# A change to a kernel

A Trainium2 kernel in raw Bass. Each change is traced through the code before it is run; then its result is given, and at the end why.

## The inputs

From the reference program:

~~~python
kernel_name = 'mk_vit_tower_d4_tok_img256_r4_88068c'
~~~

The reference program's inputs, by name, type and shape:

~~~text
x: float32 [128, 64, 64, 1]
L0_tok_p_w: float32 [32, 3]
L0_tok_p_b: float32 [32]
L0_tok_fw: float32 [4, 2, 32, 32, 12, 12, 2]
L0_tok_w1_w: float32 [4, 32, 32]
L0_tok_w1_b: float32 [4, 32]
L0_tok_w2_w: float32 [4, 32, 32]
L0_tok_w2_b: float32 [4, 32]
L0_tok_q1_w: float32 [4, 32]
L0_tok_q1_b: float32 [4]
L0_tok_q2_w: float32 [1, 4]
L0_tok_q2_b: float32 [1]
L0_attn_q_weight: float32 [64, 64]
L0_ffn_gate_w: float32 [64, 8]
L0_ffn_gate_b: float32 [8]
L0_ffn_w1: float32 [8, 64, 256]
L0_ffn_b1: float32 [8, 256]
L0_ffn_w2: float32 [8, 256, 64]
L0_ffn_b2: float32 [8, 64]
L1_attn_wqv_w: float32 [1536, 64]
L1_attn_wqv_b: float32 [1536]
L1_attn_wk: float32 [8, 64]
L1_attn_fanin_w: float32 [64, 64]
L1_attn_fanin_b: float32 [64]
L1_ffn_router_w: float32 [8, 64]
L1_ffn_w1: float32 [8, 64, 64]
L1_ffn_b1: float32 [8, 64]
L1_ffn_w2: float32 [8, 64, 64]
L1_ffn_b2: float32 [8, 64]
L2_attn_Wqkv: float32 [192, 64]
L2_attn_ln1_g: float32 [64]
L2_attn_ln1_b: float32 [64]
L2_attn_W1: float32 [64, 64]
L2_attn_b1: float32 [64]
L2_attn_W2: float32 [64, 64]
L2_attn_b2: float32 [64]
L2_attn_ln2_g: float32 [64]
L2_attn_ln2_b: float32 [64]
L2_ffn_Wr: float32 [64, 8]
L2_ffn_br: float32 [8]
L2_ffn_W1: float32 [8, 64, 128]
L2_ffn_b1: float32 [8, 128]
L2_ffn_W2: float32 [8, 128, 64]
L2_ffn_b2: float32 [8, 64]
L2_ffn_gamma: float32 [64]
L2_ffn_beta: float32 [64]
L3_attn_w_norm1: float32 [64]
L3_attn_w_qkv: float32 [64, 192]
L3_attn_w_out: float32 [64, 64]
L3_attn_b_out: float32 [64]
L3_attn_w_norm2: float32 [64]
L3_ffn_W_gat: float32 [64, 16]
L3_ffn_att_src: float32 [4, 4]
L3_ffn_att_dst: float32 [4, 4]
L3_ffn_b_gat: float32 [16]
L3_ffn_ln_gamma: float32 [16]
L3_ffn_ln_beta: float32 [16]
L3_ffn_W1: float32 [4, 64, 128]
L3_ffn_b1: float32 [4, 128]
L3_ffn_W2: float32 [4, 128, 64]
L3_ffn_b2: float32 [4, 64]
L3_ffn_edge_index: int32 [2, 262144]
~~~

## The kernel

This version passes the check below. Parts that the changes do not touch are left out, as marked.

~~~python
import numpy as np
from contextlib import ExitStack, contextmanager
import concourse.bass as bass
from concourse import mybir
F32 = mybir.dt.float32
I32 = mybir.dt.int32
BF16 = mybir.dt.bfloat16
ALU = mybir.AluOpType
ACT = mybir.ActivationFunctionType
AX = mybir.AxisListType.X
P = 128
NB = 128
S = 64
D = 64
TILES = NB * S // P
IT = 16
# ... lines 17 to 19 left out
class Tower:
    def __init__(self, nc, ctx):
        self.nc = nc
        self.ctx = ctx
        self.bank = [ctx.enter_context(nc.psum_tensor(f"bank{i}", [P, 512], F32)) for i in range(8)]
        self.sems = {}
        self.const = {}
        self.built = {}
    def name_constants(self):
        c = self.const
        self.ident, self.ones, self.upto, self.before, self.iota = c["ident"], c["ones"], c["upto"], c["before"], c["iota"]
# ... lines 31 to 33 left out
    def sb(self, name, shape, dt=F32, ctx=None):
        n = self.built[name] = self.built.get(name, 0) + 1
        return (ctx or self.ctx).enter_context(self.nc.sbuf_tensor(name if n == 1 else f"{name}_{n}", list(shape), dt))
# ... lines 37 to 41 left out
    def stage(self, *names):
# ... lines 43 to 61 left out
LAYERS, CH, M1, M2 = 4, 32, 12, 12
KX, KYG, KQ = 2 * M1, 3, 4
GI = 32
IGROUPS = NB // GI
PAIRS = GI // 2
CHUNK = 8
CHUNKS = GI // CHUNK
CC = CH // 8
def fno_constants():
    n = np.arange(S)
    kx = np.concatenate([np.arange(M1), np.arange(-M1, 0)])
    ax = 2 * np.pi * np.outer(kx, n) / S
    c = {}
    s1 = np.zeros((KX, 2, 2, 2, S))
# ... lines 76 to 82 stand in the diff
    for kq in range(KQ):
        for kg in range(KYG):
            ky = 4 * kg + kq
            w = (1 if ky == 0 else 2) / 8
            ay = 2 * np.pi * ky * n / S
            for cc in range(4):
                s2[cc, kq, kg, 0, :, cc] = (w * np.cos(ay)).reshape(2, 32)
                s2[cc, kq, kg, 1, :, cc] = (-w * np.sin(ay)).reshape(2, 32)
                f1[cc, :, :, 0, kg, kq, cc] = (np.cos(ay) / 8).reshape(2, 32).T
# ... lines 92 to 98 stand in the diff
    for m in range(2):
        f2[m, :, 0, :, 0, m] = np.cos(ax).T / 8
        f2[m, :, 0, :, 1, m] = -np.sin(ax).T / 8
        f2[m, :, 1, :, 0, m] = np.sin(ax).T / 8
        f2[m, :, 1, :, 1, m] = np.cos(ax).T / 8
    c["from_x"] = f2.reshape(P, 2 * 96)
    lin = np.linspace(0.0, 1.0, S, dtype=np.float32).astype(np.float64)
    feats = [np.repeat(lin[:, None], S, 1), np.repeat(lin[None], S, 0), np.ones((S, S))]
    sp = np.zeros((4, KQ, KYG, KX, 2, GI))
    for f, v in enumerate(feats):
        ft = np.fft.rfft2(v, norm="ortho")
        for kq in range(KQ):
            for kg in range(KYG):
                col = ft[kx, 4 * kg + kq]
                sp[f + 1, kq, kg, :, 0] = col.real[:, None]
                sp[f + 1, kq, kg, :, 1] = col.imag[:, None]
    c["grid_spectrum"] = sp.reshape(16, KYG * KX * 2 * GI)
# ... lines 116 to 119 left out
def fno_layout(x, p_w, p_b, fw, w1_w, w1_b, w2_w, w2_b, q1_w, q1_b, q2_w, q2_b):
# ... lines 121 to 123 left out
    o["image_y"] = img.reshape(IGROUPS, GI, S, S).transpose(0, 3, 1, 2)
    lin = np.linspace(0.0, 1.0, S, dtype=f32)
    feat = np.ones((4, 2, 32, NB, S), f32)
    feat[0] = img.transpose(2, 0, 1).reshape(2, 32, NB, S)
    feat[1] = lin
    feat[2] = lin.reshape(2, 32, 1, 1)
    o["features"] = feat.reshape(4, 2, 32, IGROUPS, GI * S).transpose(3, 0, 2, 1, 4).reshape(IGROUPS, P, 2 * GI * S)
    p = np.concatenate([p_w, p_b[:, None]], 1).T
    lift = np.zeros((4, KQ, KQ, CH), f32)
    for k in range(KQ):
        lift[:, k, k] = p
    o["lift"] = lift.reshape(16, P)
    o["lift_rep"] = np.repeat(p.T[:, :, None], 32, 2).reshape(CH, P)
    w = fw.reshape(LAYERS, 2, CH, CH, M1, KYG, KQ, 2)
    o["modes"] = w.transpose(0, 6, 3, 5, 1, 4, 7, 2).reshape(LAYERS, P, KYG * KX * 2 * CH)
    bd = np.zeros((2, LAYERS, KQ, CH, KQ, CH), f32)
    for k in range(KQ):
        bd[0, :, k, :, k] = w1_w.transpose(0, 2, 1)
        bd[1, :, k, :, k] = w2_w.transpose(0, 2, 1)
    o["w1_blocks"] = bd[0].reshape(LAYERS, P, P)
    o["w2_blocks"] = bd[1].reshape(LAYERS, P, P)
    b1 = np.zeros((LAYERS, 4, 32, 8), f32)
    w2r = np.zeros((LAYERS, CH, 8, 4, 32), f32)
# ... lines 147 to 150 left out
    o["b1_rep"] = b1.reshape(LAYERS, P, 8)
# ... lines 152 to 161 left out
def fno_prelude(t, d, f):
    nc = t.nc
    NM = KYG * KX * 2
    NW = NM * CH // 512
    const = f.const
    with ExitStack() as ctx:
        sb = lambda name, shape: t.sb("fp_" + name, shape, ctx=ctx)
        raw = sb("raw", [P, 2, NM * CH])
        turned = sb("turned", [P, 2, NM * CH])
# ... lines 171 to 176 left out
        with t.stage("even_in", "odd_in", "small_in", "fold_done", "fold_turned", "s_done", "s_moved", "b_sum", "qb_done", "own", "even_kept", "odd_kept", "proj_kept", "proj_ready") as \
# ... lines 178 to 182 left out
            def _(sp):
# ... lines 184 to 192 left out
                for l in range(LAYERS):
                    sp.wait_ge(fold_turned, NW * (l + 1))
                    sp.dma_start(f.folded[l], turned[:, l % 2, :]).then_inc(kept[l % 2], 16)
# ... lines 196 to 221 left out
            def _(v):
# ... lines 223 to 226 left out
                c.link(v.tensor_scalar(f.head[:], const["eye32"][:], q2_rep[:, 0:1], None, ALU.mult))
                v.wait_ge(s_done, 1)
                c.link(v.tensor_copy(proj_s[:].rearrange("p l c o -> p (l c o)")[:, 0:32 * LAYERS + 4], t.bank[7][:, 0:32 * LAYERS + 4]))
                eye = const["eye32"][:].unsqueeze(1).broadcast_to([P, 4, 32])
# ... lines 231 to 237 left out
                for l in range(LAYERS):
                    if l >= 2:
                        v.wait_ge(kept[l % 2], 16 * (l // 2))
                    for n in range(NW):
                        i = l * NW + n
                        v.wait_ge(fold_done, i + 1)
                        for k in range(8):
                            last = v.transpose(turned[:, l % 2, n * 512 + k * 64:n * 512 + (k + 1) * 64], t.bank[i % 4][:, k * 64:(k + 1) * 64])
                        last.then_inc(fold_turned, 1)
class Fno:
    def __init__(self, t, ctx, d):
        sb = lambda name, shape: t.sb("f_" + name, shape, ctx=ctx)
        self.const = {k: sb(k, d[k].shape) for k in ("to_x", "to_y", "from_y", "from_y1", "from_x", "eye32", "lift", "q2_b_rep")}
        self.w2b = sb("w2b", [P, LAYERS, P])
        self.b1r = sb("b1r", [P, LAYERS, 8])
        self.b2e = sb("b2e", [CH, LAYERS])
# ... lines 254 to 256 left out
        dram = lambda name, shape: t.nc.dram_tensor(name, shape, F32, kind="Internal").ap()
        self.folded = dram("folded", [LAYERS, P, KYG * KX * 2 * CH])
        self.projections = dram("projections", [LAYERS, P, 8 * P])
        self.h = dram("tower_h", [P, TILES, D])
def fno(t, d, ranks):
    nc = t.nc
    UNITS = IGROUPS * LAYERS
    send_at = lambda k: FIRST_SEND + 11 * k // 2
    row_done_at = lambda part: next(n for n in range(ROW_CHUNK, UNITS * CHUNKS) if rank_items(n)[1] >= COLUMN_ITEMS + (2 + part) * ROW_BINS)
    NM = KYG * KX * 2
    NF = NM * GI // 512
    ORDER = [kg * 3 + k8 for k8 in range(3) for kg in range(3)]
    with ExitStack() as ctx:
        f = Fno(t, ctx, d)
        fno_prelude(t, d, f)
# ... lines 272 to 291 stand in the diff
        d0 = rr.rearrange("p a b -> p (a b)")[:, 0:PAIRS * 24].rearrange("p (b r k q) -> p b r k q", r=2, k=KYG, q=KQ)
        names = ["g_loaded", "x0_done", "x0_moved", "x1_done", "x1_moved", "lift_done", "lift_moved", "q0_done", "q0_moved",
                 "staged", "wm_ready", "proj_in", "x_done", "x_moved", "t_done", "t_moved", "a_done", "a_moved", "y_done", "r_done", "used", "q_added",
                 "f_moved", "e_done", "e_moved", "w_done", "spec_added", "own", "relu_done", "o_done", "o_moved", "h_sent", "rows_even", "rows_odd", "counted", "summed", "based", "placed", "place_out", "scattered", "nodes_in", "nodes_used", "row_placed", "row_out"]
        names += [f"pool_column{n}" for n in range(HD_SENDS)]
        with t.stage(*names) as (block, g_loaded, x0_done, x0_moved, x1_done, x1_moved, lift_done, lift_moved, q0_done, q0_moved,
                                 staged, wm_ready, proj_in, x_done, x_moved, t_done, t_moved, a_done, a_moved, y_done, r_done, used, q_added,
                                 f_moved, e_done, e_moved, w_done, spec_added, own, relu_done, o_done, o_moved, h_sent, rows_even, rows_odd, counted, summed, based, placed, place_out, scattered, nodes_in, nodes_used, row_placed, row_out, *sent):
            rows_in = (rows_even, rows_odd)
            last_of = lambda u: u % LAYERS == LAYERS - 1
            inner = lambda u: u // LAYERS * (LAYERS - 1) + min(u % LAYERS, LAYERS - 1)
            yi = lambda u, ch, cg: (u * CHUNKS + ch) * 8 + cg
            fi = lambda u, ch, cg: (inner(u) * CHUNKS + ch) * 8 + cg
            ei = lambda u, ch, b: (inner(u) * CHUNKS + ch) * 4 + b
            @block.sync
            def _(sp):
                def group_in(gi):
                    if gi >= 1:
                        sp.wait_ge(a_done, 32 * LAYERS * gi)
                    sp.dma_start(xi, d["image_y"][gi].rearrange("y b x -> y (b x)")).then_inc(g_loaded, 16)
                    sp.dma_start(x16, d["grid_spectrum"]).then_inc(g_loaded, 16)
                    sp.dma_start(feat, d["features"][gi]).then_inc(g_loaded, 16)
                def weights_in(u):
                    if u >= 1:
                        sp.wait_ge(wm_ready, 6 * u)
                    sp.dma_start(stage[:].rearrange("p a b c e -> p (a b c e)"), f.folded[u % LAYERS]).then_inc(staged, 16)
# ... lines 318 to 321 left out
                def rows(part):
# ... lines 323 to 326 left out
                    sp.dma_start(ranks.rows[:, part % 2], ranks.edges[:, part * QC:(part + 1) * QC, :]).then_inc(rows_in[part % 2], 16)
# ... lines 328 to 330 left out
                def nodes(part):
# ... lines 332 to 336 left out
                    sp.dma_start(ranks.rows[:, 0], ranks.by_column[:, part * QC:(part + 1) * QC, :]).then_inc(nodes_in, 16)
# ... lines 338 to 342 left out
                def h_out(gi):
                    sp.wait_ge(o_moved, 2 * (gi + 1))
                    sp.dma_start(f.h[:, gi * PAIRS:(gi + 1) * PAIRS, :], hq).then_inc(h_sent, 16)
# ... lines 346 to 391 left out
            def _(pe):
                def prologue(gi):
                    pe.wait_ge(g_loaded, 48 * (gi + 1))
                    if gi >= 1:
                        pe.wait_ge(o_moved, 2 * gi)
                    for b in range(PAIRS):
                        last = pe.matmul(t.bank[0][:, b * 24:(b + 1) * 24], xi[:, b * P:(b + 1) * P], const["from_y1"][:], start=True, stop=True)
                    last.then_inc(x0_done, 1)
                    for n in range(8):
                        i = gi * 8 + n
                        if n >= 2:
                            pe.wait_ge(q0_moved, i - 1)
                        elif gi >= 1:
                            pe.wait_ge(q0_moved, gi * 8)
                        pe.matmul(t.bank[6 + n % 2][:, :], f.proj0[:], feat[:, n * 512:(n + 1) * 512], start=True, stop=True).then_inc(q0_done, 1)
                    pe.wait_ge(x0_moved, gi + 1)
                    for b in range(PAIRS):
                        i = gi * PAIRS + b
                        if b >= 2:
                            pe.wait_ge(x1_moved, i - 1)
                        for k in range(KYG):
                            for r in range(2):
                                last = pe.matmul(t.bank[1 + b % 2][0:4, k * 96:(k + 1) * 96], d0[:, b, r, k, :], const["from_x"][:, r * 96:(r + 1) * 96], start=(r == 0), stop=(r == 1))
                        last.then_inc(x1_done, 1)
                    pe.wait_ge(x1_moved, (gi + 1) * PAIRS)
                    for pos in range(NF):
                        n = ORDER[pos]
                        i = gi * NF + pos
# ... lines 420 to 464 stand in the diff
                        i = (u * CHUNKS + ch) * CHUNK + b
# ... lines 466 to 472 stand in the diff
                    if cg == 0:
                        pe.wait_ge(proj_in, 16 * (u + 1))
                        n = u * CHUNKS + ch
                        if n > 0:
                            pe.wait_ge(q_added, n)
                        for m, bins, at in ((1, P, OFFSET_CHUNK), (2, ROW_BINS, ROW_OFFSET)):
                            if n == at:
                                pe.wait_ge(counted, m)
# ... lines 481 to 485 left out
                    if not last_of(u):
# ... lines 487 to 491 left out
                        for b in range(4):
                            for hf in range(2):
                                last = pe.matmul(t.bank[6 + cg % 2][:, b * 96:(b + 1) * 96], rr[:, cg % 2 * 2 + hf, b * P:(b + 1) * P], const["from_y"][:, hf * 96:(hf + 1) * 96], start=(hf == 0), stop=(hf == 1))
                    last.then_inc(used, 1)
                def to_y(u, ch):
                    pe.wait_ge(a_moved, (u * CHUNKS + ch + 1) * CHUNK)
                    for cg in range(8):
# ... lines 499 to 501 left out
                        for hf in range(2):
                            last = pe.matmul(t.bank[cg % 2 * 2 + hf][:, :], const["to_y"][:, hf * P:(hf + 1) * P], aa[:, cg, :], start=True, stop=True)
# ... lines 504 to 507 left out
                def from_x(u, ch):
                    pe.wait_ge(f_moved, fi(u, ch, 7) + 1)
                    for b in range(4):
# ... lines 511 to 513 left out
                        for k in range(KYG):
                            for r in range(2):
                                last = pe.matmul(t.bank[6 + b % 2][:, k * 96:(k + 1) * 96], dd[:, b, r, k, :], const["from_x"][:, r * 96:(r + 1) * 96], start=(r == 0), stop=(r == 1))
                        last.then_inc(e_done, 1)
                def blend(u):
                    pe.wait_ge(e_moved, ei(u, 3, 3) + 1)
                    pe.wait_ge(q_added, (u + 1) * CHUNKS)
                    for pos in range(NF):
                        n = ORDER[pos]
                        if pos >= 4:
                            pe.wait_ge(spec_added, inner(u) * NF + pos - 3)
                        pe.matmul(t.bank[4 + pos % 4][:, :], f.w2b[:, u % LAYERS, :], fb[:, n * 512:(n + 1) * 512], start=True, stop=True).then_inc(w_done, 1)
                def head(gi):
                    pe.wait_ge(relu_done, 2 * (gi + 1))
                    for n in range(2):
                        for b in range(8):
                            for hf in range(2):
                                last = pe.matmul(t.bank[n][:, b * D + hf * 32:b * D + hf * 32 + 32], qa[:, hf, (8 * n + b) * P:(8 * n + b + 1) * P], f.head[:], start=True, stop=True)
                        last.then_inc(o_done, 1)
# ... lines 533 to 541 stand in the diff
                        if ch + 1 < CHUNKS:
                            to_x(u, ch + 1)
                        if not last_of(u):
                            from_x(u, ch)
                    if last_of(u):
                        head(u // LAYERS)
                    else:
                        blend(u)
            @block.scalar
            def _(act):
                def expand(u, k4):
                    if k4 == 0:
                        act.wait_ge(staged, 16 * (u + 1))
                        if u >= 1:
# ... lines 556 to 563 stand in the diff
                    for n in range(8):
                        i = gi * 8 + n
                        act.wait_ge(q0_done, i + 1)
                        act.activation(qa[:].rearrange("p a b -> p (a b)")[:, n * 512:(n + 1) * 512], t.bank[6 + n % 2][:, :], ACT.Copy).then_inc(q0_moved, 1)
                    for b in range(PAIRS):
                        act.wait_ge(x1_done, gi * PAIRS + b + 1)
                        dst = x16[0:4, :].rearrange("p (k m b) -> p k m b", k=KYG, b=GI)[:, :, :, 2 * b:2 * b + 2]
                        act.activation(dst, t.bank[1 + b % 2][0:4, 0:288].rearrange("p (k m b) -> p k m b", k=KYG, b=2), ACT.Copy).then_inc(x1_moved, 1)
                    for pos in range(NF):
# ... lines 573 to 597 stand in the diff
                    dst = dd.rearrange("p b r k m -> p b (r k m)").rearrange("p b (f c) -> p b f c", c=CH)[:, :, :, n0:n0 + 4]
                    act.activation(dst, t.bank[6 + cg % 2][:, 0:384].rearrange("p (b f c) -> p b f c", b=4, c=4), ACT.Copy).then_inc(f_moved, 1)
                def rectified(u, ch):
                    for cg in range(8):
                        i = yi(u, ch, cg)
                        act.wait_ge(y_done, i + 1)
                        if i >= 2:
                            act.wait_ge(used, i - 1)
# ... lines 606 to 612 left out
                def in_modes(u, ch):
                    for b in range(4):
                        act.wait_ge(e_done, ei(u, ch, b) + 1)
                        i0 = ch * CHUNK + 2 * b
                        dst = fb.rearrange("p (k m b) -> p k m b", k=KYG, b=GI)[:, :, :, i0:i0 + 2]
                        act.activation(dst, t.bank[6 + b % 2][:, 0:288].rearrange("p (k m b) -> p k m b", k=KYG, b=2), ACT.Copy).then_inc(e_moved, 1)
                def head(gi):
                    act.wait_ge(q_added, CHUNKS * LAYERS * (gi + 1))
                    for hf in range(2):
                        act.activation(qa[:, hf, :], qa[:, hf, :], ACT.Relu, bias=f.qb[:, 0:1]).then_inc(relu_done, 1)
                    for n in range(2):
                        act.wait_ge(o_done, 2 * gi + n + 1)
                        act.activation(hq[:, n * 8:(n + 1) * 8, :], t.bank[n][:, :].rearrange("p (k d) -> p k d", d=D), ACT.Identity, bias=const["q2_b_rep"][:, 0:1]).then_inc(o_moved, 1)
                for u in range(UNITS):
                    if u % LAYERS == 0:
# ... lines 628 to 639 stand in the diff
                        if ch + 1 < CHUNKS:
                            in_x(u, ch + 1)
                        if not last_of(u):
                            in_modes(u, ch)
                    if last_of(u):
                        head(u // LAYERS)
            @block.vector
            def _(v):
                c = Chain(v, own)
                def rank_part(n):
# ... lines 650 to 659 left out
                    lo, hi = rank_items(n)
                    for item in range(lo, hi):
# ... lines 662 to 672 left out
                for u in range(UNITS):
                    gi = u // LAYERS
                    for ch in range(CHUNKS):
                        rank_part(u * CHUNKS + ch)
                        if u % LAYERS == 0 and ch == 0:
                            v.wait_ge(q0_moved, 8 * (gi + 1))
# ... lines 679 to 683 left out
                    if not last_of(u):
                        for pos in range(NF):
                            n = ORDER[pos]
                            s = spec_f[:, n * 512:(n + 1) * 512]
                            v.wait_ge(w_done, inner(u) * NF + pos + 1)
                            add = v.tensor_tensor(s, s, t.bank[4 + pos % 4][:, :], ALU.add)
                            if pos == 0:
                                c.link(add)
                                dc = spec[0:CH, 0, 0, 0, :]
                                add = v.tensor_scalar(dc, dc, f.b2e[:, u % LAYERS:u % LAYERS + 1], None, ALU.add)
                            add.then_inc(spec_added, 1)
        return f.h
def norm_stage(t, src, dst, eps, centre=True, gain=None, shift=None, add_src=False):
# ... lines 697 to 726 left out
def turn_stage(t, src, dst):
    nc = t.nc
    with t.stage("turned", "moved") as (block, turned, moved):
        G = src.shape[1] // GT
        @block.tensor
        def _(pe):
            for g in range(G):
# ... lines 734 to 737 left out
                last.then_inc(turned, 1)
        @block.scalar
        def _(act):
            for g in range(G):
                act.wait_ge(turned, g + 1)
                act.activation(dst[0:D, g * 512:(g + 1) * 512], t.bank[g % 2][0:D, :], ACT.Copy).then_inc(moved, 1)
# ... lines 744 to 977 left out
def experts(t, name, make_gate, E, F, act_fn, w1, b1, w2, b2, base, finish, gain=None, shift=None, beside=None):
# ... lines 979 to 982 left out
    wide = 2 * pair // per
    steps = E // wide
    HR = 6
    half = P // pair
    with ExitStack() as ctx:
        sb = lambda n, shape: t.sb(f"{name}_{n}", shape, ctx=ctx)
# ... lines 989 to 1002 left out
        with t.stage(*names, *gate_sems, "f_loaded", "pool_first0", "pool_first1") as (block, own, centred, squared, var_ready, std_ready, x_ready, xt_turned, xt_moved, l_done, gates_ready,
# ... lines 1004 to 1022 left out
            def _(pe):
# ... lines 1024 to 1051 left out
                def first(n):
# ... lines 1053 to 1099 left out
            def _(act):
# ... lines 1101 to 1109 left out
                for i in range(CK):
                    squares(i)
                    root(i)
                    for j in range(4 * i, 4 * i + 4):
                        act.wait_ge(xt_turned, j + 1)
                        act.activation(xt[:, j * 512:(j + 1) * 512], t.bank[j % 2][:, :], ACT.Copy).then_inc(xt_moved, 1)
                gate.scalar(act)
                for n in range(GS * steps):
                    g, s = n // steps, n % steps
                    if s == 0 and (g == 0 or g + 1 < GS):
                        for gg in ([0, 1] if g == 0 else [g + 1]):
# ... lines 1121 to 1123 left out
                            act.activation(gate_t[0:E, gg % 2, :], gt_bank[0:E, :], ACT.Copy).then_inc(gt_moved, 1)
# ... lines 1125 to 1138 left out
            def _(v):
# ... lines 1140 to 1188 left out
                def guard_out(i):
                    hi = t.h[:, i * IT:(i + 1) * IT, :]
                    ai, lo, to = acc[:, i * IT:(i + 1) * IT, :], x[:, :, 0, :], sq[:]
# ... lines 1192 to 1239 left out
def dense_stage(t, src_t, w, dst, width, base=None, K=D + 1):
    per = 512 // width if width > D else GT
    IT = dst.shape[1]
# ... lines 1243 to 1428 left out
def l1_attention(t, wq, wk, wvf, wvb, fan, fan_b, by_row):
# ... lines 1430 to 1432 left out
    with ExitStack() as ctx:
        sb = lambda name, shape: t.sb("a1_" + name, shape, ctx=ctx)
# ... lines 1435 to 1449 left out
        at = sb("at", [P, 2, 4, P])
# ... lines 1451 to 1464 left out
        with t.stage(*names) as (block, own, centred, squared, var_ready, std_ready, x_ready, xt_turned, xt_moved,
# ... lines 1466 to 1535 left out
            def _(act):
                def turned_in(g, j):
# ... lines 1538 to 1541 left out
                    now = slice(4 * j, 4 * j + 4)
# ... lines 1543 to 1562 left out
                def exp1(k):
                    act.wait_ge(sum_done, I16 * (k + 1))
                    act.activation(ex[:], sums[k % 2][:, :], ACT.Exp, scale=-0.125).then_inc(ex_done, 1)
# ... lines 1566 to 1568 left out
                def exp2(k):
# ... lines 1570 to 1572 left out
                    act.activation(a[:, k % 2].rearrange("p h s -> p (h s)"), sums[k % 2][:, :], ACT.Exp, scale=-0.125).then_inc(a_done, 1)
# ... lines 1574 to 1580 left out
                def backs(k):
                    act.wait_ge(vb_done, k + 1)
                    act.activation(vb[:, k % 2].rearrange("p m c w -> p (m c w)"), any_b[:, :], ACT.Copy).then_inc(vb_moved, 1)
# ... lines 1584 to 1591 left out
                def outs(k):
# ... lines 1593 to 1595 left out
                    act.activation(ot[:, k // GP % 2, k % GP, :], out_b[:, k % 2 * S:k % 2 * S + S], ACT.Copy).then_inc(o_moved, 1)
                def gate(g):
# ... lines 1598 to 1600 left out
                    act.activation(sg[:], ot[:, g % 2], ACT.Sigmoid, scale=1.702).then_inc(sg_done, 1)
# ... lines 1602 to 1633 left out
            def _(pe):
# ... lines 1635 to 1670 left out
                def add_log(k):
                    pe.wait_ge(ln_done, k + 1)
                    pe.matmul(sums[k % 2][:, :], t.eight[:, :], ln[:], start=False, stop=True, skip_group_check=True).then_inc(add_done, 1)
# ... lines 1674 to 1683 left out
                def turn(k):
                    pe.wait_ge(a_done, k + 1)
                    if k >= 1:
                        pe.wait_ge(at_moved, k)
                    for n in range(4):
                        last = pe.transpose(turn_b[:, n * P:(n + 1) * P], a[:, k % 2, 2 * n:2 * n + 2, :].rearrange("p e s -> p (e s)"), t.ident[:, :])
                    last.then_inc(turn_done, 1)
# ... lines 1691 to 1748 left out
ROWS = LISTED // RUN
HD, EX = 4, 4
# ... lines 1751 to 1755 left out
class Scatter:
    def __init__(self, t, ctx, name, n, place, edges, dst):
        self.n, self.place, self.edges, self.dst = n, place, edges, dst
        self.idx = t.sb(name + "_idx", [P, n], I32, ctx=ctx)
        self.rows = t.sb(name + "_rows", [P, n, 2], I32, ctx=ctx)
    def fetch(self, sp, step, loaded):
        sp.dma_start(self.idx[:], self.place[:, bass.ds(step * self.n, self.n)]).then_inc(loaded, 16)
        sp.dma_start(self.rows[:], self.edges[:, bass.ds(step * self.n, self.n), :]).then_inc(loaded, 16)
    def fetch_all(self, sp, loaded):
        sp.dma_start(self.idx[:], self.place).then_inc(loaded, 16)
        sp.dma_start(self.rows[:], self.edges).then_inc(loaded, 16)
        sp.wait_ge(loaded, 32)
    def send_some(self, p, first, count, sent):
        for k in range(first, first + count):
            p.indirect_dma_start(out=self.dst, out_offset=bass.IndirectOffsetOnAxis(ap=self.idx[:, k:k + 1], axis=0),
                                 in_=self.rows[:, k, :], in_offset=None).then_inc(sent, 16)
    def send(self, p, sent):
        for k in range(self.n):
            p.indirect_dma_start(out=self.dst, out_offset=bass.IndirectOffsetOnAxis(ap=self.idx[:, k:k + 1], axis=0),
                                 in_=self.rows[:, k, :], in_offset=None).then_inc(sent, 16)
# ... lines 1776 to 1778 left out
STEP_COLS = 44
PART_STEPS = QC // STEP_COLS
# ... lines 1781 to 1788 left out
def rank_items(n):
    first = (46, 22, 22, 22, 16)
# ... lines 1791 to 1798 left out
    lo = start + sum(per[m % 4] for m in range(origin, n))
    return min(lo, end), min(lo + per[n % 4], end)
class EdgeRank:
    def __init__(self, t, ctx, d):
        sb = lambda name, shape, dt=F32: t.sb("r_" + name, shape, dt, ctx=ctx)
# ... lines 1804 to 1806 left out
        self.edges, self.dst = d["listed"], d["sorted1"]
# ... lines 1808 to 1815 left out
        self.rows = sb("rows", [P, 2, QC, 2], I32)
# ... lines 1817 to 1837 left out
    def send(self, p, k, lo, hi, sent):
        for j in range(lo, hi):
            at = k % PART_STEPS * STEP_COLS + j
            p.indirect_dma_start(out=self.dst, out_offset=bass.IndirectOffsetOnAxis(ap=self.pos[:, k // PART_STEPS, at:at + 1], axis=0),
                                 in_=self.rows[:, k // PART_STEPS % 2, at, :], in_offset=None).then_inc(sent, 16)
def clamp_edges(t, d, rank):
    with ExitStack() as ctx:
        sb = lambda name, shape, dt=F32: t.sb("s_" + name, shape, dt, ctx=ctx)
# ... lines 1846 to 1876 left out
def find_starts(t, d, start):
    with ExitStack() as ctx:
        where = t.sb("s_where", [P, TILES], I32, ctx=ctx)
        with t.stage("pool_sent", "f_loaded", "sent") as (block, gathered, loaded, sent):
            @block.gpsimd
            def _(p):
                p.wait_ge(loaded, 16)
                for k in range(TILES):
                    p.indirect_dma_start(out=start[:, 0, k:k + 1], out_offset=None, in_=d["place2"],
                                         in_offset=bass.IndirectOffsetOnAxis(ap=where[:, k:k + 1], axis=0)).then_inc(gathered, 16)
# ... lines 1887 to 1895 left out
def graph_attention(t, d, start, wg, att_src, att_dst, b_gat, gamma, beta, scores):
    nc = t.nc
    NEG = -1e30
    with ExitStack() as outer:
        tails = t.sb("g_tails", [P, CHUNKS_E, 3, 20], ctx=outer)
        with ExitStack() as ctx:
# ... lines 1902 to 1915 left out
            with nc.Fori(0, STEPS) as it:
# ... lines 1917 to 1919 left out
                with t.stage("sent") as (block, sent):
                    @block.sync
                    def _(sp):
                        sp.dma_start(d["table"].rearrange("(i k p) f -> i p k f", p=P, k=IT)[bass.ds(it, 1)].squeeze(0), tab[:]).then_inc(sent, 16)
# ... lines 1924 to 1926 left out
            first = sb("first", [P, 2], I32)
# ... lines 1928 to 1944 left out
            def chunk(fetched, now):
                with t.stage("f_loaded", "own", "staged", "pool_gathered", "em", "ee_ready", "st_ready", "sent") as (block, loaded, own, staged, gathered, em, ee_ready, st_ready, sent):
                    if fetched is not None:
                        c_in, k_in = fetched
                        @block.gpsimd
                        def _(p):
                            p.wait_ge(staged, 1)
                            p.indirect_dma_start(out=g0[:, k_in, :], out_offset=None, in_=d["table"], in_offset=bass.IndirectOffsetOnAxis(ap=first[:, k_in:k_in + 1], axis=0)).then_inc(gathered, 16)
                            for j in range(RUN):
                                p.indirect_dma_start(out=g[:, k_in, j, :], out_offset=None, in_=d["table"], in_offset=bass.IndirectOffsetOnAxis(ap=idx[:, k_in, j:j + 1], axis=0)).then_inc(gathered, 16)
                            p.wait_ge(gathered, 16 * (RUN + 1))
                    @block.sync
                    def _(sp):
# ... lines 1958 to 1962 left out
                        if now is not None:
                            sp.wait_ge(st_ready, 1)
                            sp.dma_start(d["states"].rearrange("(c p j) f -> c p (j f)", p=P, j=RUN)[bass.ds(now[0], 1)].squeeze(0), st[:].rearrange("p j h f -> p (j h f)")).then_inc(sent, 16)
                            sp.wait_ge(sent, 16)
                    @block.vector
                    def _(v):
                        c = Chain(v, own)
                        if fetched is not None:
# ... lines 1971 to 1975 left out
                            v.tensor_copy(first[:, k_in:k_in + 1], begin[:]).then_inc(staged, 1)
# ... lines 1977 to 2029 left out
        with ExitStack() as ctx:
# ... lines 2031 to 2036 left out
            back = sb("back", [20, 2, ROWS])
            with t.stage("turned", "moved") as (block, turned, moved):
                @block.tensor
                def _(pe):
                    for n in range(CHUNKS_E):
# ... lines 2042 to 2045 left out
                        last.then_inc(turned, 1)
                @block.vector
                def _(v):
                    for n in range(CHUNKS_E):
                        v.wait_ge(turned, n + 1)
# ... lines 2051 to 2072 left out
            with t.stage("turned", "moved", "own", "sent") as (block, turned, moved, own, sent):
                @block.tensor
                def _(pe):
                    for n in range(CHUNKS_E):
# ... lines 2077 to 2080 left out
                        last.then_inc(turned, 1)
                @block.vector
                def _(v):
                    c = Chain(v, own)
                    for n in range(CHUNKS_E):
                        v.wait_ge(turned, n + 1)
# ... lines 2087 to 2100 left out
        with ExitStack() as ctx:
# ... lines 2102 to 2112 left out
            s1 = sb("s1", [P, TILES])
            s2 = sb("s2", [P, TILES])
            with t.stage("own", "staged", "pool_gathered", "diffs", "exped", "var_ready", "std_ready") as (block, own, staged, gathered, diffs, exped, var_ready, std_ready):
                @block.gpsimd
                def _(p):
                    p.wait_ge(staged, 1)
                    for k in range(TILES):
                        p.indirect_dma_start(out=se[:, k].rearrange("p h f -> p (h f)"), out_offset=None, in_=d["states"], in_offset=bass.IndirectOffsetOnAxis(ap=end[:, k:k + 1], axis=0)).then_inc(gathered, 16)
                        p.indirect_dma_start(out=sc[:, k].rearrange("p h f -> p (h f)"), out_offset=None, in_=d["carries"], in_offset=bass.IndirectOffsetOnAxis(ap=row[:, 1, k:k + 1], axis=0)).then_inc(gathered, 16)
                    p.wait_ge(gathered, 32 * TILES)
                @block.scalar
                def _(act):
# ... lines 2125 to 2128 left out
                    act.activation(s2[:], s2[:], ACT.Sqrt).then_inc(std_ready, 1)
                @block.vector
                def _(v):
# ... lines 2132 to 2162 left out
                    wide = lambda q: q.unsqueeze(1).broadcast_to([P, TILES, HD * EX])
# ... lines 2164 to 2169 left out
                    v.tensor_scalar(s2[:], s2[:], 1.0 / 16, 1e-5, ALU.mult, ALU.add).then_inc(var_ready, 1)
# ... lines 2171 to 2199 left out
def rows(v):
# ... lines 2201 to 2302 left out
def kernel(**inputs):
# ... lines 2304 to 2314 left out
    const = dram("c_", shape_constants())
# ... lines 2316 to 2322 left out
~~~

## The check

Each version is built for the chip and then run in the instruction-level simulator with its race detector on. The run must end, and the outputs must be finite and agree with the reference within bounds. A version can fail by a data race, a semaphore race, a deadlock, NaN or inf, wrong values, a read of memory that it has not written, or a refusal by the build. The simulator fills memory that was never written with NaN and refuses most reads of bytes that still belong to an earlier tile.

## Change 1, to the kernel above

~~~diff
--- before.py
+++ after.py
@@ -76,7 +76,8 @@
     for g in range(2):
         s1[:, 0, g, g] = np.cos(ax) / 8
         s1[:, 1, g, g] = -np.sin(ax) / 8
-    c["to_x"] = s1.reshape(KX * 4, 2 * S)
+    back = np.stack([-s1.reshape(KX, 2, 2, 2 * S)[:, 1], s1.reshape(KX, 2, 2, 2 * S)[:, 0]], 1)
+    c["to_x"] = np.concatenate([s1.reshape(KX * 4, 2 * S), back.reshape(KX * 4, 2 * S)], 1)
     s2 = np.zeros((4, KQ, KYG, 2, 2, 4, 32))
     f1 = np.zeros((4, 32, 2, 2, KYG, KQ, 4))
     fx = np.zeros((S, 2, KYG, KQ))
@@ -92,7 +93,8 @@
                 f1[cc, :, :, 1, kg, kq, cc] = (-np.sin(ay) / 8).reshape(2, 32).T
             fx[:, 0, kg, kq] = np.cos(ay) / 8
             fx[:, 1, kg, kq] = -np.sin(ay) / 8
-    c["to_y"] = s2.reshape(96, 2 * P)
+    s2 = s2.reshape(48, 2, 2 * P).transpose(1, 0, 2)
+    c["to_y"] = np.concatenate([s2[0], np.zeros((16, 2 * P)), s2[1]], 0)
     c["from_y"] = f1.reshape(P, 2 * 96)
     c["from_y1"] = fx.reshape(S, 24)
     f2 = np.zeros((2, S, 2, KX, 2, 2))
@@ -272,20 +274,20 @@
         const = f.const
         sb = lambda name, shape, dt=F32: t.sb("f_" + name, shape, dt, ctx=ctx)
         spec = sb("spec", [P, KYG, KX, 2, GI])
-        bb = sb("bb", [P, GI, 4, 96])
+        bb = sb("bb", [P, GI * 4 * 48])
         qa = sb("qa", [P, 2, GI * S])
         space = sb("space", [P, 15360])
         stage = sb("stage", [P, KYG, KX, 2, CH])
         proj = sb("proj", [P, 8, 4, 32])
-        wm = space[:, 0:9216].rearrange("p (a b c e) -> p a b c e", a=KYG, b=KX, c=4)
-        vv = space[:, 9216:15360].rearrange("p (a b c e) -> p a b c e", a=2, b=2, c=16)
-        aa = space[0:96, 0:4096].rearrange("p (c n) -> p c n", c=8)
+        wm = space[:, 0:6912].rearrange("p (a b c e) -> p a b c e", a=KYG, b=KX, c=3)
+        vv = space[:, 9216:15360].rearrange("p (q o m) -> p q o m", q=KQ, o=16)
+        aa = space[0:112, 0:4096].rearrange("p (c n) -> p c n", c=8)
         rr = space[:, 4096:6144].rearrange("p (k n) -> p k n", k=4)
         dd = space[:, 6144:9216].rearrange("p (b r k m) -> p b r k m", b=4, r=2, k=KYG)
         fb = space[:, 9216:13824]
         hq = space[:, 13824:14848].rearrange("p (k d) -> p k d", d=D)
         spec_f = spec[:].rearrange("p a b c e -> p (a b c e)")
-        flat = bb[:].rearrange("p a b c -> p (a b c)")
+        flat = bb[:]
         xi = flat[0:S, 0:GI * S]
         feat = flat[:, GI * S:3 * GI * S]
         x16 = fb[0:16, :]
@@ -420,45 +422,41 @@
                         if pos >= 3:
                             pe.wait_ge(lift_moved, i - 2)
                         pe.matmul(t.bank[3 + pos % 3][:, :], const["lift"][:], x16[:, n * 512:(n + 1) * 512], start=True, stop=True).then_inc(lift_done, 1)
-                def mix(u, half):
+                def mix(u):
                     gi, l = u // LAYERS, u % LAYERS
                     for k4 in range(KX // 4):
-                        i = u * 12 + half * 6 + k4
-                        if half == 0:
-                            pe.wait_ge(wm_ready, 6 * u + k4 + 1)
-                            if l == 0:
-                                pe.wait_ge(lift_moved, gi * NF + 3 * (k4 // 2) + 3 if k4 >= 2 else gi * NF + NF)
-                            else:
-                                pe.wait_ge(spec_added, inner(u - 1) * NF + 3 * (k4 // 2) + 3)
+                        i = u * 6 + k4
+                        pe.wait_ge(wm_ready, 6 * u + k4 + 1)
+                        if l == 0:
+                            pe.wait_ge(lift_moved, gi * NF + 3 * (k4 // 2) + 3 if k4 >= 2 else gi * NF + NF)
+                        else:
+                            pe.wait_ge(spec_added, inner(u - 1) * NF + 3 * (k4 // 2) + 3)
                         if i >= 2:
                             pe.wait_ge(x_moved, i - 1)
                         for j in range(4):
                             kx = k4 * 4 + j
                             for r in range(2):
                                 for kg in range(KYG):
-                                    for q in range(2):
-                                        kq = 2 * half + q
+                                    for kq in range(KQ):
                                         rows = slice(32 * kq, 32 * kq + 32)
-                                        out = t.bank[2 * (k4 % 2) + q][32 * kg:32 * kg + 32, :].rearrange("p (r o m) -> p r m o", r=2, m=16)[:, :, 4 * j:4 * j + 4, :]
+                                        out = t.bank[kq][32 * kg:32 * kg + 32, k4 % 2 * 256:k4 % 2 * 256 + 256].rearrange("p (o m) -> p m o", m=16)[:, 4 * j:4 * j + 4, :]
                                         w = wm[rows, kg, kx].rearrange("p a o -> p (a o)")
                                         lo = (1 - r) * CH
-                                        first = w[:, lo:lo + 2 * CH]
-                                        rhs = bass.AP(first.tensor, first.offset, [list(first.ap[0]), [CH, 2], [16, 4], [1, 16]])
-                                        last = pe.matmul(out, spec[rows, kg, kx, r, :], rhs, start=(r == 0), stop=(r == 1), skip_group_check=True)
+                                        last = pe.matmul(out, spec[rows, kg, kx, r, :], w[:, lo:lo + 2 * CH], start=(r == 0), stop=(r == 1), skip_group_check=True)
                         last.then_inc(x_done, 1)
-                def turn(u, half):
-                    pe.wait_ge(x_moved, u * 12 + half * 6 + 6)
+                def turn(u):
+                    pe.wait_ge(x_moved, 6 * u + 6)
                     for n in range(16):
-                        q, rot, c2 = n // 8, n // 4 % 2, n % 4
-                        i = u * 32 + half * 16 + n
+                        kq, c2 = n // 4, n % 4
+                        i = u * 16 + n
                         if i >= 4:
                             pe.wait_ge(t_moved, i - 3)
                         for c1 in range(4):
-                            last = pe.transpose(t.bank[4 + n % 4][0:96, c1 * 96:(c1 + 1) * 96], vv[0:96, q, rot, c2 * 4 + c1, :], t.ident[0:96, 0:96])
+                            last = pe.transpose(t.bank[4 + n % 4][0:96, c1 * 96:(c1 + 1) * 96], vv[0:96, kq, c2 * 4 + c1, :], t.ident[0:96, 0:96])
                         last.then_inc(t_done, 1)
                 def to_x(u, ch):
                     if ch == 0:
-                        pe.wait_ge(t_moved, 32 * (u + 1))
+                        pe.wait_ge(t_moved, 16 * (u + 1))
                     else:
                         pe.wait_ge(r_done, yi(u, ch - 1, 6) + 1)
                     for b in range(CHUNK):
@@ -466,7 +464,10 @@
                         if i >= 2:
                             pe.wait_ge(a_moved, i - 1)
                         for c2 in range(4):
-                            last = pe.matmul(t.bank[b % 2][0:96, c2 * P:(c2 + 1) * P], bb[0:96, ch * CHUNK + b, c2, :], const["to_x"][:], start=True, stop=True)
+                            at = ((ch * CHUNK + b) * 4 + c2) * 48
+                            wide = min(64, GI * 4 * 48 - at)
+                            pe.matmul(t.bank[b % 2][0:wide, c2 * P:(c2 + 1) * P], bb[0:96, at:at + wide], const["to_x"][:, 0:P], start=True, stop=True, skip_group_check=True)
+                            last = pe.matmul(t.bank[b % 2][64:112, c2 * P:(c2 + 1) * P], bb[0:96, at:at + 48], const["to_x"][:, P:2 * P], start=True, stop=True, skip_group_check=True)
                         last.then_inc(a_done, 1)
                 def use(u, ch, cg):
                     pe.wait_ge(r_done, yi(u, ch, cg) + 1)
@@ -533,9 +534,8 @@
                 for u in range(UNITS):
                     if u % LAYERS == 0:
                         prologue(u // LAYERS)
-                    for half in range(2):
-                        mix(u, half)
-                        turn(u, half)
+                    mix(u)
+                    turn(u)
                     to_x(u, 0)
                     for ch in range(CHUNKS):
                         to_y(u, ch)
@@ -556,8 +556,7 @@
                             act.wait_ge(used, 32 * u)
                     now = slice(4 * k4, 4 * k4 + 4)
                     act.activation(wm[:, :, now, 1:3, :].rearrange("p a b c e -> p a b (c e)"), stage[:, :, now].rearrange("p a b c e -> p a b (c e)"), ACT.Copy)
-                    act.activation(wm[:, :, now, 0, :], stage[:, :, now, 1, :], ACT.Copy, scale=-1.0)
-                    act.activation(wm[:, :, now, 3, :], stage[:, :, now, 0, :], ACT.Copy, scale=-1.0).then_inc(wm_ready, 1)
+                    act.activation(wm[:, :, now, 0, :], stage[:, :, now, 1, :], ACT.Copy, scale=-1.0).then_inc(wm_ready, 1)
                 def prologue(gi):
                     act.wait_ge(x0_done, gi + 1)
                     act.activation(d0.rearrange("p b r k q -> p (b r k q)"), t.bank[0][:, 0:PAIRS * 24], ACT.Copy).then_inc(x0_moved, 1)
@@ -573,25 +572,23 @@
                         n = ORDER[pos]
                         act.wait_ge(lift_done, gi * NF + pos + 1)
                         act.activation(spec_f[:, n * 512:(n + 1) * 512], t.bank[3 + pos % 3][:, :], ACT.Copy).then_inc(lift_moved, 1)
-                def mixed(u, half, k4):
-                    act.wait_ge(x_done, u * 12 + half * 6 + k4 + 1)
-                    if half == 0 and k4 == 0 and u % LAYERS == 0 and u >= 1:
+                def mixed(u, k4):
+                    act.wait_ge(x_done, u * 6 + k4 + 1)
+                    if k4 == 0 and u % LAYERS == 0 and u >= 1:
                         act.wait_ge(h_sent, 16 * (u // LAYERS))
-                    for q in range(2):
-                        dst = vv[0:96, q].rearrange("p r o m -> p (r o) m")[:, :, k4 * 16:(k4 + 1) * 16]
-                        last = act.activation(dst, t.bank[2 * (k4 % 2) + q][0:96, :].rearrange("p (c m) -> p c m", m=16), ACT.Copy)
+                    for kq in range(KQ):
+                        last = act.activation(vv[0:96, kq, :, k4 * 16:(k4 + 1) * 16], t.bank[kq][0:96, k4 % 2 * 256:k4 % 2 * 256 + 256].rearrange("p (o m) -> p o m", m=16), ACT.Copy)
                     last.then_inc(x_moved, 1)
-                def turned(u, half):
+                def turned(u):
                     for n in range(16):
-                        q, rot, c2 = n // 8, n // 4 % 2, n % 4
-                        kq = 2 * half + q
-                        act.wait_ge(t_done, u * 32 + half * 16 + n + 1)
-                        dst = bb[0:96, :, c2, :].rearrange("p b (c k g r) -> p k r c g b", c=4, k=KQ, g=KYG)[:, kq, rot]
+                        kq, c2 = n // 4, n % 4
+                        act.wait_ge(t_done, u * 16 + n + 1)
+                        dst = bb[0:96, :].rearrange("p (b e c k g) -> p e k c g b", b=GI, e=4, c=4, k=KQ, g=KYG)[:, c2, kq]
                         act.activation(dst, t.bank[4 + n % 4][0:96, 0:384].rearrange("p (c g b) -> p c g b", c=4, g=KYG), ACT.Copy).then_inc(t_moved, 1)
                 def in_x(u, ch):
                     for b in range(CHUNK):
                         act.wait_ge(a_done, (u * CHUNKS + ch) * CHUNK + b + 1)
-                        act.activation(aa[:, :, b * S:(b + 1) * S], t.bank[b % 2][0:96, :].rearrange("p (c x) -> p c x", x=S), ACT.Copy).then_inc(a_moved, 1)
+                        act.activation(aa[:, :, b * S:(b + 1) * S], t.bank[b % 2][0:112, :].rearrange("p (c x) -> p c x", x=S), ACT.Copy).then_inc(a_moved, 1)
                 def spread(u, ch, cg):
                     act.wait_ge(used, yi(u, ch, cg) + 1)
                     n0 = channel(cg, 0)
@@ -628,12 +625,11 @@
                         prologue(u // LAYERS)
                     for k4 in range(4):
                         expand(u, k4)
-                    for half in range(2):
-                        for k4 in range(KX // 4):
-                            mixed(u, half, k4)
-                            if half == 0 and k4 < 2:
-                                expand(u, 4 + k4)
-                        turned(u, half)
+                    for k4 in range(KX // 4):
+                        mixed(u, k4)
+                        if k4 < 2:
+                            expand(u, 4 + k4)
+                    turned(u)
                     in_x(u, 0)
                     for ch in range(CHUNKS):
                         rectified(u, ch)
~~~

### Trace

1. Hunks in order.
- Constants: `to_x` grows from [96,128] to [96,256] through `back`; `to_y` becomes 48 + 16 zero + 48 = 112 rows by 256.
- Buffers: `bb` is [P,6144]; `wm` has c=3 in `space` 0:6912; `vv` is (q o m) at 9216:15360; `aa` has 112 partitions.
- PE `mix`/`turn`: no halves. Banks 0 to 3 are indexed by `kq` with half-bank columns; `x_done`/`x_moved` count 6 per u, `t_done`/`t_moved` 16 per u.
- PE `to_x`: two matmuls per c2, into partitions 0:wide and 64:112.
- ACT `expand` loses one copy; `mixed`, `turned`, `in_x` and both driver loops follow.

2. Algebra of `to_x`. The old slots of `wm` were (-im, re, im, -re). Rotation 0 gave (Zr, Zi) and rotation 1 gave (Zi, -Zr). With rows (kx, r, g) the old second result was cos·Zi + sin·Zr. The new block stacks `-s1[:,1]` = +sin/8 against Zr and `s1[:,0]` = cos/8 against Zi. This is the same number, and `back.reshape(KX * 4, 2 * S)` is 96 by 128. It closes.

3. `to_y` rows. Old rows were (cc, kq, kg, r). `reshape(48, 2, 2 * P).transpose(1, 0, 2)` puts r first. Rows 0:48 are r=0, 48:64 are zero and 64:112 are r=1. `bb` stores (c k g) in each 48-column block, so index c·12 + k·3 + g agrees. Contraction over 112 rows matches `aa` with 112.

4. Sizes. `wm`: 3·24·3·32 = 6912. `vv`: 4·16·96 = 6144, ending at 15360. `bb`: 32·4·48 = 6144, and `feat` ends at 3·32·64 = 6144. `bb` and `wm` shrink; the two constants grow. Space closes.

5. Do the wide reads in `to_x` stay in bounds and meet written bytes? The first trip has at = 0, wide 64, so it takes 16 columns of the next block. The last has at = (31·4+3)·48 = 6096, wide = min(64, 48) = 48. `turned` writes every (b, e, c, k, g), and `pe.wait_ge(t_moved, 16 * (u + 1))` waits for all 16 copies. In that last trip, bank 1 rows 48:64, columns 384:512 are not rewritten, yet `in_x` reads 0:112. The data there come from b = 5 of the same chunk, c2 = 3, where wide was 64. By the Trainium skill's PSUM page `first_mm` clears bits and not data, so the values are finite and meet zero rows of `to_y`.

6. Operand legality in `to_x`. Outputs start at partitions 0 and 64, with at most 64 columns, so each fits a 64-wide column tile; both take K=96 from partition 0. The columns of different c2 never accumulate, so bits cleared by a later start do no harm. It closes.

7. `mix` operands. `w` has 96 columns; r=0 takes 32:96 (re, im), r=1 takes 0:64 (-im, re). The output view is [32, 4, 16] and the moving operand [32, 64]; both hold 64 elements in the same order, column = 16a + o to m = 4j + a. Whether the builder wants equal ranks is not printed. Each bank receives row tile `kq` only, so two row tiles never share a bank. For fixed kq and kg, r=0 is followed by r=1 before the next j starts, so no start cuts an open group.

8. Counts. For u=0: k4=0 gives i=0, k4=5 gives i=5. ACT waits `x_done` 1..6 and raises `x_moved` to 6; `turn` waits 6. For u=1 they run 7..12 and `turn` waits 12. In `turn`, i runs 16u..16u+15 with `t_moved` i-3. `expand(u, 4)` follows `mixed(u, 0)`, while PE's k4=4 needs `wm_ready` 6u+5; nothing in rounds 0 to 3 needs it. `wm_ready` moves onto the last remaining copy of the strict FIFO ACT, still 6 per u. No cycle.

9. Old contents of the overlays. `vv` covers `fb`, but `mixed` waits for `x_done`, which follows all blend matmuls on PE, and matmuls complete in program order. The `h_sent` wait for `hq` stays at k4 == 0. Banks 4 to 7 are free for `turn`, since k4=4 and 5 wait `spec_added` up to 9 = NF, or for l=0 all of `lift_moved`. These close.

10. Do PE and ACT meet in banks 0 to 3? The old bank was `2 * (k4 % 2) + q`, so consecutive rounds used different banks. Now PE writes `t.bank[kq][32 * kg:32 * kg + 32, k4 % 2 * 256:k4 % 2 * 256 + 256]` and ACT reads `t.bank[kq][0:96, k4 % 2 * 256:k4 % 2 * 256 + 256]`. Only the columns alternate.

11. Trips for u=0. Round 0 writes columns 0:256 of all four banks and raises `x_done` to 1. ACT then starts four reads of 0:256 in partitions 0:96. Round 1 has i=1, so `if i >= 2` adds no wait on `x_moved`. Its `wm_ready` 2 can already be met, as four `expand` calls precede `mixed(u, 0)`; its `lift_moved` wait is met too. PE therefore writes 256:512 of banks 0 to 3 in quadrants 0 to 2 while ACT may read 0:256 of those banks and quadrants.

12. A middle trip: i=3 waits `x_moved` 2, which covers rounds 0 and 1. Round 2's reads of the same banks stay open. At i=5 the wait is 4, and round 4's reads are open. The bytes are disjoint, so each half is safe as data from overwriting.

13. Is disjointness enough? The PSUM page says a TensorE write and a ScalarE read in one bank and quadrant at one time collide, even at disjoint columns, with wrong data read, and that guarding goes by bank × quadrant. No wait between round i and `x_moved` i exists, and no other semaphore supplies it. In l1_attention, `out_b[:, k % 2 * S:k % 2 * S + S]` also halves a bank, but its waits are left out, so it settles nothing about how the checker treats halves.

14. Weighing. Algebra, layouts, counts and overlays hold. The fault met first is the half-bank alternation in `mix` against `mixed`, present from the second round. A builder objection to the unequal ranks of step 7 is possible but unsupported. If the detector works by bytes alone, the version would pass. The forecast is a PSUM bank conflict between TensorE and ScalarE in banks 0 to 3.

Verdict before the run: it fails with a data race (chance of passing: 40 in 100).

### Result

The version failed with a data race.

~~~text
PsumBankConflict: PSUM bank conflict (core 0): Activation READ(bank0) and the earlier PE WRITE(bank0) both use PSUM bank 0, partitions 0-31, and nothing orders them: the earlier instruction is PE instruction #296 and engine Activation is only synchronized with PE instructions through #295.
Prior Instruction I-7727 :  PE Matmult wait:S[lift_moved]>=9 out=[dt.float32@bank0_set+256:[[512, 32], [1, 4], [16, 16]]] in=[dt.float32@f_space_set+416:[[15360, 32], [1, 64]], dt.float32@f_spec_set+256:[[4608, 32], [1, 32]]] start_tensor_calc=True stop_tensor_calc=False tile_size=(32, 32) tile_position=(0, 0) 
Current Instruction I-32185 : ACT Activation wait:S[x_done]>=1 out=[dt.float32@f_space_set+9216:[[15360, 96], [96, 16], [1, 16]]] in=[dt.float32@bank0_set:[[512, 96], [1, 256]], 0, 1, 0] func=ActivationFunctionType.Copy 
~~~

## Trying a fix

Steps 10 to 13 found this fault. PE instruction #296 opens round 1 at bank0 column 256, while Activation's read waits only `x_done` 1, reached through #295. Round i needs `x_moved` i before its first write; the half-bank columns can stay.

~~~diff
--- before.py
+++ after.py
@@ -432,6 +432,6 @@
                         else:
                             pe.wait_ge(spec_added, inner(u - 1) * NF + 3 * (k4 // 2) + 3)
-                        if i >= 2:
-                            pe.wait_ge(x_moved, i - 1)
+                        if i >= 1:
+                            pe.wait_ge(x_moved, i)
                         for j in range(4):
                             kx = k4 * 4 + j
~~~

After round i-1 `mixed` has raised `x_moved` to i, so all four bank reads end before round i writes. `mixed` needs only `x_done` i for that increment, and `expand(u, 4 + k4)` follows it, so no cycle appears. At k4 = 0 the count is 6u, already met by `turn`. The remaining risk is a fault that this one hid, such as the wide reads in `to_x` or rows 48 to 63 of the last trip; both recount well. Chance of passing: 82 in 100.

The patched version passed the check.

The run confirms that `x_moved` i before round i removes the conflict, and that `to_x` and its wide reads pass the check (not run on a chip). The patch cures the fault. It gives up the overlap of a round's matmuls with the previous round's copies, so nothing now depends on the alternating halves. "`mixed` needs only `x_done` i" is false: at k4 = 0 of units 4, 8 and 12 it also waits for `h_sent`, without a cycle.

## Why change 1 failed

The rule is in the Trainium skill's PSUM page: TensorE writing and ScalarE reading one bank and quadrant together collide, even at disjoint columns. Before the change, `t.bank[2 * (k4 % 2) + q]` gave consecutive rounds different banks, and the wait on `x_moved` i-1 covered reuse two rounds later. A chip whose accesses overlapped would raise the error and could read wrong data (not run).

The trace in hindsight. The forecast was right. Steps 10 to 13 decided it: same banks, no wait in round 1, and bank × quadrant as the unit of guarding.

One sentence of step 13 is too broad: that no wait on `x_moved` i precedes round i holds only for rounds 1 to 5 of a unit. Round 0 of a later unit, i = 6u, comes after `turn`, which has waited for `x_moved` 6u. The forecast does not rest on that round.

The result settles step 14's doubt whether the detector works by bytes alone: it does not. It also settles step 7's doubt on unequal ranks, since the message prints an output of [1, 4], [16, 16] against a moving operand of [1, 64], so the build took it. Step 13 rightly let the left-out waits of l1_attention settle nothing. The patched version passed with the new `to_x`, `to_y` and overlays of steps 2 to 6 unchanged; the failing run stopped earlier.

To carry over. When double buffering moves from separate PSUM banks to column halves of one bank, check that a wait orders each TensorE write after the other engine's read of that bank and quadrant. Where no other wait or drain orders the two engines, a wait that lags one round behind is enough only while neighbouring rounds use different banks or different quadrants.
